# Attention phase: score and transpose PSUM buffers regrouped to three banks each, with per-tile evacuation and a wider row-minimum ring

A Trainium2 kernel in raw Bass, reviewed for correctness before it was run.

## The reference

~~~python
import numpy as np
import jax
import jax.numpy as jnp
def _softmax(x, axis=-1):
    return jax.nn.softmax(x, axis=axis)
def _gelu(x):
    return jax.nn.gelu(x, approximate=True)
def _silu(x):
    return jax.nn.silu(x)
def _sigmoid(x):
    return jax.nn.sigmoid(x)
def _layernorm(x, axis=-1, eps=1e-05):
    m = jnp.mean(x, axis=axis, keepdims=True)
    v = jnp.var(x, axis=axis, keepdims=True)
    return (x - m) / jnp.sqrt(v + eps)
def _scatter_add(tgt, idx, src, axis=0):
    return tgt.at[idx].add(src)
def _segment_sum(src, seg, n):
    return jax.ops.segment_sum(src, seg, n)
kernel_name = 'mk_cond_seq_d2_seqx_r4_04f29e'
def setup_inputs(seed: int=0):
    np.random.seed(seed)
    _w = jnp.asarray
    def _rec_inputs():
        import jax
        import jax.numpy as jnp
        _rk = jax.random.key(seed)
        x = -0.0002928 + 1 * jax.random.normal(jax.random.fold_in(_rk, 1), (8, 512, 256), jnp.float32)
        _lenS = 512 - jax.random.randint(jax.random.fold_in(_rk, 7), (8,), 0, max(1, 512 // 4) + 1, jnp.int32)
        _lenS2 = 512 - jax.random.randint(jax.random.fold_in(_rk, 8), (8,), 0, max(1, 512 // 4) + 1, jnp.int32)
        itok_B_0_7 = jax.random.randint(jax.random.fold_in(_rk, 11), (8,), 0, 8, jnp.int32)
        itok_B_34_63 = jax.random.randint(jax.random.fold_in(_rk, 13), (8,), 34, 64, jnp.int32)
        fside_Bx16xSxS_0 = -1.47943e-05 + 1.00017 * jax.random.normal(jax.random.fold_in(_rk, 14), (8, 16, 512, 512), jnp.float32)
        _validS = jnp.arange(512)[None, :] < _lenS[:, None]
        _validS2 = jnp.arange(512)[None, :] < _lenS2[:, None]
        _causal = jnp.tril(jnp.ones((512, 512), dtype=bool))
        mask_Bx1xSxS_bk0 = jnp.logical_not(jnp.broadcast_to(_validS[:, None, None, :], (8, 1, 512, 512)))
        return (x, itok_B_0_7, itok_B_34_63, fside_Bx16xSxS_0, mask_Bx1xSxS_bk0)
    x, itok_B_0_7, itok_B_34_63, fside_Bx16xSxS_0, mask_Bx1xSxS_bk0 = _rec_inputs()
    def _L0_cond_setup():
        import jax, jax.numpy as jnp
        import numpy as np
        E, H, I = (8, 256, 1024)
        B, S = (4, 256)
        LN_EPS = 1e-12
        key = jax.random.key(seed)
        ks = jax.random.split(key, 8)
        x = jax.random.normal(ks[0], (B, S, H), dtype=jnp.float32)
        expert_idx = jax.random.randint(ks[1], (B,), 0, E, dtype=jnp.int64)
        Wi = jax.random.normal(ks[2], (E, H, I), dtype=jnp.float32) * 0.02
        bi = jnp.zeros((E, I), dtype=jnp.float32)
        Wo = jax.random.normal(ks[3], (E, I, H), dtype=jnp.float32) * 0.02
        bo = jnp.zeros((E, H), dtype=jnp.float32)
        gamma = jnp.ones((E, H), dtype=jnp.float32)
        beta = jnp.zeros((E, H), dtype=jnp.float32)
        return {'input_tensor': x, 'expert_idx': expert_idx, 'Wi': Wi, 'bi': bi, 'Wo': Wo, 'bo': bo, 'gamma': gamma, 'beta': beta}
    _L0_cond_all = _L0_cond_setup()
    _L0_cond_in = {k: v for k, v in _L0_cond_all.items() if k in ('Wi', 'bi', 'Wo', 'bo', 'gamma', 'beta')}
    del _L0_cond_all
    def _L1_cond_setup():
        import jax, jax.numpy as jnp
        import numpy as np
        import math
        D_MODEL = 256
        N_HEAD = 16
        HEAD_DIM = D_MODEL // N_HEAD
        D_FF = 1024
        NUM_STEPS = 100.0
        RESCALE = 4000.0
        EPS = 1e-05
        def _sin_emb(t):
            half = D_MODEL // 2
            x = t.astype(jnp.float32) / NUM_STEPS * RESCALE
            freqs = jnp.exp(jnp.arange(half, dtype=jnp.float32) * (-math.log(10000.0) / (half - 1)))
            e = x[:, None] * freqs[None, :]
            return jnp.concatenate([jnp.sin(e), jnp.cos(e)], axis=-1)
        def _ln(x):
            m = jnp.mean(x, axis=-1, keepdims=True)
            v = jnp.var(x, axis=-1, keepdims=True)
            return (x - m) / jnp.sqrt(v + EPS)
        def _gelu2(x):
            return x * jax.nn.sigmoid(1.702 * x)
        key = jax.random.key(seed)
        ks = jax.random.split(key, 24)
        B, S, D, F = (4, 128, D_MODEL, D_FF)
        std = 0.02
        inp = {'src': jax.random.normal(ks[0], (B, S, D), dtype=jnp.float32), 'src_mask': jax.random.randint(ks[1], (B, 1, S, S), 0, 2).astype(bool), 'timestep': jax.random.randint(ks[2], (B,), 0, 100, dtype=jnp.int32), 'attention_bias': jax.random.normal(ks[3], (B, N_HEAD, S, S), dtype=jnp.float32), 'W_ada': jax.random.normal(ks[4], (D, 2 * D), dtype=jnp.float32) * std, 'b_ada': jnp.zeros((2 * D,), dtype=jnp.float32), 'Wq': jax.random.normal(ks[5], (D, D), dtype=jnp.float32) * std, 'bq': jnp.zeros((D,), dtype=jnp.float32), 'Wk': jax.random.normal(ks[6], (D, D), dtype=jnp.float32) * std, 'bk': jnp.zeros((D,), dtype=jnp.float32), 'Wv': jax.random.normal(ks[7], (D, D), dtype=jnp.float32) * std, 'bv': jnp.zeros((D,), dtype=jnp.float32), 'Wo': jax.random.normal(ks[8], (D, D), dtype=jnp.float32) * std, 'bo': jnp.zeros((D,), dtype=jnp.float32), 'W1': jax.random.normal(ks[9], (D, F), dtype=jnp.float32) * std, 'b1': jnp.zeros((F,), dtype=jnp.float32), 'W2': jax.random.normal(ks[10], (F, D), dtype=jnp.float32) * std, 'b2': jnp.zeros((D,), dtype=jnp.float32), 'g2': jnp.ones((D,), dtype=jnp.float32), 'beta2': jnp.zeros((D,), dtype=jnp.float32)}
        return inp
    _L1_cond_all = _L1_cond_setup()
    _L1_cond_in = {k: v for k, v in _L1_cond_all.items() if k in ('W_ada', 'b_ada', 'Wq', 'bq', 'Wk', 'bk', 'Wv', 'bv', 'Wo', 'bo', 'W1', 'b1', 'W2', 'b2', 'g2', 'beta2')}
    del _L1_cond_all
    return {'x': x, 'itok_B_0_7': itok_B_0_7, 'itok_B_34_63': itok_B_34_63, 'fside_Bx16xSxS_0': fside_Bx16xSxS_0, 'mask_Bx1xSxS_bk0': mask_Bx1xSxS_bk0, 'L0_cond_Wi': _L0_cond_in['Wi'], 'L0_cond_bi': _L0_cond_in['bi'], 'L0_cond_Wo': _L0_cond_in['Wo'], 'L0_cond_bo': _L0_cond_in['bo'], 'L0_cond_gamma': _L0_cond_in['gamma'], 'L0_cond_beta': _L0_cond_in['beta'], 'L1_cond_W_ada': _L1_cond_in['W_ada'], 'L1_cond_b_ada': _L1_cond_in['b_ada'], 'L1_cond_Wq': _L1_cond_in['Wq'], 'L1_cond_bq': _L1_cond_in['bq'], 'L1_cond_Wk': _L1_cond_in['Wk'], 'L1_cond_bk': _L1_cond_in['bk'], 'L1_cond_Wv': _L1_cond_in['Wv'], 'L1_cond_bv': _L1_cond_in['bv'], 'L1_cond_Wo': _L1_cond_in['Wo'], 'L1_cond_bo': _L1_cond_in['bo'], 'L1_cond_W1': _L1_cond_in['W1'], 'L1_cond_b1': _L1_cond_in['b1'], 'L1_cond_W2': _L1_cond_in['W2'], 'L1_cond_b2': _L1_cond_in['b2'], 'L1_cond_g2': _L1_cond_in['g2'], 'L1_cond_beta2': _L1_cond_in['beta2']}
def reference(x, itok_B_0_7, itok_B_34_63, fside_Bx16xSxS_0, mask_Bx1xSxS_bk0, L0_cond_Wi, L0_cond_bi, L0_cond_Wo, L0_cond_bo, L0_cond_gamma, L0_cond_beta, L1_cond_W_ada, L1_cond_b_ada, L1_cond_Wq, L1_cond_bq, L1_cond_Wk, L1_cond_bk, L1_cond_Wv, L1_cond_bv, L1_cond_Wo, L1_cond_bo, L1_cond_W1, L1_cond_b1, L1_cond_W2, L1_cond_b2, L1_cond_g2, L1_cond_beta2):
    import jax
    import jax.numpy as jnp
    def _L0_cond_ref(input_tensor, expert_idx, Wi, bi, Wo, bo, gamma, beta):
        import jax, jax.numpy as jnp
        import numpy as np
        E, H, I = (8, 256, 1024)
        B, S = (4, 256)
        LN_EPS = 1e-12
        Wi_b = Wi[expert_idx]
        bi_b = bi[expert_idx]
        Wo_b = Wo[expert_idx]
        bo_b = bo[expert_idx]
        g_b = gamma[expert_idx]
        be_b = beta[expert_idx]
        h = jax.nn.gelu(jnp.einsum('bsh,bhi->bsi', input_tensor, Wi_b) + bi_b[:, None, :], approximate=False)
        o = jnp.einsum('bsi,bih->bsh', h, Wo_b) + bo_b[:, None, :]
        r = o + input_tensor
        mu = jnp.mean(r, axis=-1, keepdims=True)
        var = jnp.mean(jnp.square(r - mu), axis=-1, keepdims=True)
        y = (r - mu) * jax.lax.rsqrt(var + LN_EPS)
        return y * g_b[:, None, :] + be_b[:, None, :]
    def _L1_cond_ref(src, src_mask, timestep, attention_bias, W_ada, b_ada, Wq, bq, Wk, bk, Wv, bv, Wo, bo, W1, b1, W2, b2, g2, beta2):
        import jax, jax.numpy as jnp
        import numpy as np
        import math
        D_MODEL = 256
        N_HEAD = 16
        HEAD_DIM = D_MODEL // N_HEAD
        D_FF = 1024
        NUM_STEPS = 100.0
        RESCALE = 4000.0
        EPS = 1e-05
        def _sin_emb(t):
            half = D_MODEL // 2
            x = t.astype(jnp.float32) / NUM_STEPS * RESCALE
            freqs = jnp.exp(jnp.arange(half, dtype=jnp.float32) * (-math.log(10000.0) / (half - 1)))
            e = x[:, None] * freqs[None, :]
            return jnp.concatenate([jnp.sin(e), jnp.cos(e)], axis=-1)
        def _ln(x):
            m = jnp.mean(x, axis=-1, keepdims=True)
            v = jnp.var(x, axis=-1, keepdims=True)
            return (x - m) / jnp.sqrt(v + EPS)
        def _gelu2(x):
            return x * jax.nn.sigmoid(1.702 * x)
        B, S, D = src.shape
        emb = jax.nn.silu(_sin_emb(timestep)) @ W_ada + b_ada
        scale, shift = jnp.split(emb[:, None, :], 2, axis=-1)
        x = _ln(src) * (1.0 + scale) + shift
        q = (x @ Wq + bq).reshape(B, S, N_HEAD, HEAD_DIM).transpose(0, 2, 1, 3)
        k = (x @ Wk + bk).reshape(B, S, N_HEAD, HEAD_DIM).transpose(0, 2, 1, 3)
        v = (x @ Wv + bv).reshape(B, S, N_HEAD, HEAD_DIM).transpose(0, 2, 1, 3)
        scores = jnp.einsum('bhqd,bhkd->bhqk', q / math.sqrt(HEAD_DIM), k)
        scores = scores + attention_bias
        scores = jnp.where(src_mask, -jnp.inf, scores.astype(jnp.float32))
        probs = jax.nn.softmax(scores, axis=-1).astype(v.dtype)
        ctx = jnp.einsum('bhqk,bhkd->bhqd', probs, v)
        ctx = ctx.transpose(0, 2, 1, 3).reshape(B, S, D)
        x = x + (ctx @ Wo + bo)
        h = _ln(x) * g2 + beta2
        ff = _gelu2(h @ W1 + b1) @ W2 + b2
        return x + ff
    x = _L0_cond_ref(x, itok_B_0_7, L0_cond_Wi, L0_cond_bi, L0_cond_Wo, L0_cond_bo, L0_cond_gamma, L0_cond_beta)
    x = _L1_cond_ref(x, mask_Bx1xSxS_bk0, itok_B_34_63, fside_Bx16xSxS_0, L1_cond_W_ada, L1_cond_b_ada, L1_cond_Wq, L1_cond_bq, L1_cond_Wk, L1_cond_bk, L1_cond_Wv, L1_cond_bv, L1_cond_Wo, L1_cond_bo, L1_cond_W1, L1_cond_b1, L1_cond_W2, L1_cond_b2, L1_cond_g2, L1_cond_beta2)
    return x
_drawn_inputs = setup_inputs
def setup_inputs(seed=0):
    import zlib
    import numpy as np
    out = dict(_drawn_inputs(seed))
    spreads = {'L0_cond_bi': (0.0, 0.1),
     'L0_cond_bo': (0.0, 0.1),
     'L0_cond_gamma': (1.0, 0.2),
     'L0_cond_beta': (0.0, 0.1),
     'L1_cond_b_ada': (0.0, 0.1),
     'L1_cond_bq': (0.0, 0.8),
     'L1_cond_bk': (0.0, 0.8),
     'L1_cond_bv': (0.0, 0.267),
     'L1_cond_bo': (0.0, 0.1),
     'L1_cond_b1': (0.0, 0.1),
     'L1_cond_b2': (0.0, 0.1),
     'L1_cond_g2': (1.0, 0.6),
     'L1_cond_beta2': (0.0, 0.676)}
    factors = {'fside_Bx16xSxS_0': 8.0, 'L1_cond_Wq': 8.0, 'L1_cond_Wk': 8.0}
    for name, (base, spread) in spreads.items():
        noise = np.random.default_rng([zlib.crc32(name.encode()), seed]).standard_normal(out[name].shape)
        drawn = base * np.exp(spread * noise) if base else spread * noise
        out[name] = jnp.asarray(drawn.astype(out[name].dtype))
    for name, factor in factors.items():
        out[name] = (out[name] * factor).astype(out[name].dtype)
    return out
~~~

## The kernel before

This version passed the check below.

Parts that the change does not touch are left out, as marked.

~~~python
from contextlib import ExitStack
import concourse.bass as bass
from concourse import mybir
F32 = mybir.dt.float32
F32R = mybir.dt.float32r
BF16 = mybir.dt.bfloat16
I32 = mybir.dt.int32
U8 = mybir.dt.uint8
ALU = mybir.AluOpType
ACT = mybir.ActivationFunctionType
AX = mybir.AxisListType
B, S, D, I, H, HD = 8, 512, 256, 1024, 16, 16
NT = S // 128
NK = D // 128
NM = I // 128
VW = HD + 1
NEG = -1.0e30
TERMS = [(0, 0), (0, 1), (1, 0), (1, 1), (0, 2), (2, 0)]
KR = HD * len(TERMS)
class Queue:
    def __init__(self, nc, ctx, name):
        self.nc, self.ctx, self.name = nc, ctx, name
        self.items = []
        self.phase()
    def phase(self):
        self.n = 0
        self.sem = self.ctx.enter_context(self.nc.semaphore(f"s_{self.name}{len(self.items)}"))
    def op(self, fn, *waits, inc=True):
        if inc:
            self.n += 1
        self.items.append((fn, [w for w in waits if w], (self.sem, 1) if inc else None))
        return (self.sem, self.n) if inc else None
    def dma(self, slot, out, in_, *waits, **kw):
# ... lines 34 to 36 left out
    def wait(self, *waits):
        self.items.append((None, [w for w in waits if w], None))
    def last(self):
        return (self.sem, self.n) if self.n else None
    def emit(self, eng):
        passed = {}
        for fn, waits, inc in self.items:
            for sem, v in waits:
                if passed.get(sem.name, 0) < v:
# ... lines 46 to 50 left out
            if inc:
                ins.then_inc(*inc)
def program(nc, x, x_t, itok, tstep, bias, mask, Wi, bi, Wo0, bo0, gam, bet, Wada, bada, Wq, bq, Wk, bk, Wv, bv,
            Wo, bo, W1, b1, W2, b2, g2, be2, ident, freqs, out):
    with ExitStack() as ctx:
        sp, pe, act, dve, pool = (Queue(nc, ctx, n) for n in ("sp", "pe", "act", "dve", "pool"))
        slots = []
        def slot(name):
            s = [ctx.enter_context(nc.semaphore(f"d_{name}")), 0]
            slots.append(s)
            return s
        def dram(name, shape, dt):
            return nc.dram_tensor(name, shape, dt, kind="Internal").ap()
# ... lines 64 to 70 left out
        def sbuf(stack, name, shape, dt=F32):
            return stack.enter_context(nc.sbuf_tensor(f"t_{name}", shape, dt))
# ... lines 73 to 83 left out
        def phase(body):
            with ExitStack() as st:
                body(st)
        def mm3(dst, pairs, *waits):
            todo = [(lh[a], rh[c]) for lh, rh in pairs for a, c in ((0, 0), (0, 1), (1, 0))]
            for n, (l, r) in enumerate(todo):
                end = n == len(todo) - 1
                t = pe.op(lambda e, l=l, r=r, n=n, end=end: e.matmul(dst, l, r, start=n == 0, stop=end),
                          *(waits if n == 0 else ()), inc=end)
            return t
        def rsqrt(v, y, a, hv, *waits):
            k = dve.op(lambda e: e.tensor_scalar(a.bitcast(I32), v.bitcast(I32), 1, None, ALU.arith_shift_right), *waits)
            t = dve.op(lambda e: e.tensor_scalar(hv, v, -0.5, None, ALU.mult), *waits)
            k = dve.op(lambda e: e.tensor_scalar(y.bitcast(I32), a.bitcast(I32), -1.0, 1597463007.0, ALU.mult, ALU.add), k)
            for _ in range(3):
# ... lines 99 to 102 left out
            return k
        def layernorm(src, dst, st, mv, sm, eps, t_src, *free):
            ks = []
            for t in range(NT):
# ... lines 107 to 125 left out
        def _(st):
            def sb(name, shape, dt=F32):
                return sbuf(st, name, shape, dt)
            psX = st.enter_context(nc.psum_tensor("psX", [128, NK, 512], F32))
            psH = [st.enter_context(nc.psum_tensor(f"psH{i}", [128, 512], F32)) for i in range(2)]
            psO = st.enter_context(nc.psum_tensor("psO", [128, NT, D], F32))
            psQ = [st.enter_context(nc.psum_tensor(f"psQ{i}", [128, 512], F32)) for i in range(2)]
# ... lines 133 to 178 left out
            def ix(b):
                return bass.ds(expert[b], 1)
            def dyn(sl, dst, src, *waits):
                sl[1] += 16
                sp.items.append((lambda e: e.dma_start(dst(), src()), [w for w in waits if w], (sl[0], 16)))
                return (sl[0], sl[1])
            def load_wi(b, *waits):
# ... lines 186 to 216 left out
            PI = 3.1415925
            for c in range(2):
                k = dve.op(lambda e, c=c: e.tensor_scalar(n_, e_, 0.15915494309189535, 0.25 * c, ALU.mult, ALU.add), k)
                k = dve.op(lambda e: e.tensor_scalar(n_, n_, 12582912.0, None, ALU.add), k)
                k = dve.op(lambda e: e.tensor_scalar(n_, n_, -12582912.0, None, ALU.add), k)
                k = dve.op(lambda e: e.scalar_tensor_tensor(out=r_, in0=n_, scalar=-6.28125, in1=e_, op0=ALU.mult, op1=ALU.add), k)
                k = dve.op(lambda e: e.scalar_tensor_tensor(out=r_, in0=n_, scalar=-0.0019350051879882812, in1=r_, op0=ALU.mult, op1=ALU.add), k)
                k = dve.op(lambda e: e.scalar_tensor_tensor(out=r_, in0=n_, scalar=-3.0199159819e-07, in1=r_, op0=ALU.mult, op1=ALU.add), k)
                if c:
                    k = dve.op(lambda e: e.tensor_scalar(r_, r_, 1.5707963267948966, None, ALU.add), k)
                k = dve.op(lambda e, c=c: e.tensor_scalar(sc_[c], r_, PI, -PI, ALU.min, ALU.max), k)
                t_sin.append(k)
            sn, ex = em[:, 5, :], em[:, 6, :]
            ta = act.op(lambda e: e.activation(sn, em[:, 4, :], ACT.Sin), *t_sin)
            ta2 = act.op(lambda e: e.activation(ex, sn, ACT.Exp, scale=-1.0), ta)
            k = dve.op(lambda e: e.tensor_scalar(ex, ex, 1.0, None, ALU.add), ta2)
            k = dve.op(lambda e: e.reciprocal(ex, ex), k)
            k = dve.op(lambda e: e.tensor_tensor(ex, ex, sn, ALU.mult), k)
# ... lines 235 to 237 left out
            t_silb = k2
            t_bad = dve.op(lambda e: e.tensor_scalar(bad[:, 0:D], bad[:, 0:D], 1.0, None, ALU.add), t_c)
            t_ss = {}
            for b in range(B):
                for c in range(2):
                    t = pe.op(lambda e, b=b, c=c: e.matmul(psQ[b % 2][:, :], silb[c][:, b, :], wad[:, c, :], start=c == 0, stop=c == 1),
                              t_silb, t_c, t_ss.get(b - 2), inc=c == 1)
                t_ss[b] = dve.op(lambda e, b=b: e.tensor_tensor(ss[:, b, :], psQ[b % 2][:, :], bad, ALU.add), t, t_bad)
            t_emb = t_ss[B - 1]
            t_w = {}
            for n in "qkv":
                src, hl = wstage[n][:, 0:NK, :], wsm[n]
                k = act.op(lambda e, hl=hl, src=src: e.activation(hl[0][:, :, :], src, ACT.Copy), t_c)
                t_w[n] = pool.op(lambda e, hl=hl, src=src: e.tensor_tensor(hl[1][:, :, :], src, hl[0][:, :, :].bitcast(F32), ALU.subtract), k)
            t_bq = dve.op(lambda e: e.tensor_scalar(bqk[:, 0, :], bqk[:, 0, :], 0.25, None, ALU.mult), t_c)
            t_one = dve.op(lambda e: e.memset(v17[:, :, :, HD:VW], 1.0))
            tk = {}
            def split_wi(b, *free):
                k = act.op(lambda e: e.activation(wi_s[0][:, :, :], wi_f[:, :, :], ACT.Copy), t_wi[b], *free)
                tk["wi", b] = pool.op(lambda e: e.tensor_tensor(wi_s[1][:, :, :], wi_f[:, :, :], wi_s[0][:, :, :].bitcast(F32), ALU.subtract), k, *free)
                if b + 1 < B:
                    t_wi[b + 1] = load_wi(b + 1, tk["wi", b])
            def split_wo(b, *free):
                k = act.op(lambda e: e.activation(wo_s[0][:, :, :], wo_f[:, :, :], ACT.Copy), t_wo[b], *free)
                tk["wo", b] = pool.op(lambda e: e.tensor_tensor(wo_s[1][:, :, :], wo_f[:, :, :], wo_s[0][:, :, :].bitcast(F32), ALU.subtract), k, *free)
                if b + 1 < B:
                    t_wo[b + 1] = load_wo(b + 1, tk["wo", b])
            def split_xt(b, *free):
                k = act.op(lambda e: e.activation(xT[0][:, :, :], xt[:, :, :], ACT.Copy), t_xt[b], *free)
                tk["xT", b] = dve.op(lambda e: e.tensor_tensor(xT[1][:, :, :], xt[:, :, :], xT[0][:, :, :].bitcast(F32), ALU.subtract), k)
                if b + 1 < B:
                    t_xt[b + 1] = load_xt(b + 1, tk["xT", b])
            def turn(src, dst, t_src, dst_free):
                for kk in range(NK):
                    for t in range(NT):
                        p = pe.op(lambda e, kk=kk, t=t: e.transpose(psX[:, kk, t * 128:(t + 1) * 128], src[:, t, kk * 128:(kk + 1) * 128], idf[:, :]),
                                  t_src, tk.get("psX"), t_idf, inc=(kk == NK - 1 and t == NT - 1))
                k = act.op(lambda e: e.activation(dst[0][:, :, :], psX[:, :, :], ACT.Copy), p, dst_free)
                tk["psX"] = dve.op(lambda e: e.tensor_tensor(dst[1][:, :, :], psX[:, :, :], dst[0][:, :, :].bitcast(F32), ALU.subtract), k)
                return tk["psX"]
            def hidden(b, side, steps):
                for m in range(NM):
                    ms = slice(m * 128, (m + 1) * 128)
                    p = mm3(psH[m % 2][:, :], [([w[:, kk, ms] for w in wi_s], [z[:, kk, :] for z in xT]) for kk in range(NK)],
                            tk["wi", b], tk["xT", b], tk.get(("gelu_ps", m % 2)))
                    f = hf[m % 3]
                    g = act.op(lambda e, m=m, f=f, b=b: e.activation(f[:, :], psH[m % 2][:, :], ACT.Gelu, bias=bis[b % 2][:, m:m + 1]),
                               p, t_sm[b], tk.get(("hf", m % 3)))
                    tk["gelu_ps", m % 2] = g
                    k = act.op(lambda e, m=m, f=f: e.activation(hT[0][:, m, :], f[:, :], ACT.Copy), g, tk.get(("O", b - 1)))
                    k = dve.op(lambda e, m=m, f=f: e.tensor_tensor(hT[1][:, m, :], f[:, :], hT[0][:, m, :].bitcast(F32), ALU.subtract), k)
                    tk["hf", m % 3] = k
# ... lines 290 to 293 left out
            def down(b, t):
                ts = slice(t * 128, (t + 1) * 128)
                tk["O", b] = mm3(psO[:, t, :], [([z[:, m, ts] for z in hT], [w[:, m, :] for w in wo_s]) for m in range(NM)],
                                 tk["hT", b], tk["wo", b], tk.get(("r1", b - 1)))
            def add_bo(b):
                tk["xb", b] = pool.op(lambda e: e.tensor_tensor(xb[b % 2][:, :, :], xs[b % 2][:, :, :], bc(ob[b % 2][:, 0, :], NT), ALU.add),
                                      t_x[b], t_sm[b], tk.get(("r1", b - 2)), t_w["v"])
            def norms(b):
                o = ob[b % 2]
                k = dve.op(lambda e: e.tensor_tensor(r1[:, :, :], psO[:, :, :], xb[b % 2][:, :, :], ALU.add), tk["xb", b], tk["O", b], t_w["k"])
                tk["r1", b] = k
                yield
                k = yield from layernorm(r1, y1, stt, mv, sm, 1e-12, k, t_w["q"])
                k = dve.op(lambda e: e.tensor_tensor(y1[:, :, :], y1[:, :, :], bc(o[:, 1, :], NT), ALU.mult), k, t_sm[b])
                yield
                k = pool.op(lambda e: e.tensor_tensor(y1[:, :, :], y1[:, :, :], bc(o[:, 2, :], NT), ALU.add), k)
                tk["small", b] = k
                yield
# ... lines 312 to 314 left out
                yield
                tk["x2", b] = pool.op(lambda e: e.tensor_tensor(z[:, :, :], z[:, :, :], bc(ss[:, b, D:2 * D], NT), ALU.add), k)
                if b + 2 < B:
                    t_x[b + 2] = load_x(b + 2, tk["r1", b])
                    t_sm[b + 2] = load_small(b + 2, tk["gelu", b], tk["small", b])
            d_p, d_v, d_x2 = [slot(f"p{i}") for i in range(2)], slot("v"), [slot(f"x2{i}") for i in range(2)]
            def qkv(b):
                for n, (w, scale) in enumerate((("q", 0.25), ("k", 1.0))):
                    for mt in range(NK):
                        ms = slice(mt * 128, (mt + 1) * 128)
                        p = mm3(psQ[mt][:, :], [([u[:, kk, ms] for u in wsm[w]], [z[:, kk, :] for z in x2T]) for kk in range(NK)],
                                t_w[w], tk["x2T", b], tk.get(("psQ", mt)), t_emb)
                        k = act.op(lambda e, mt=mt, n=n, scale=scale: e.activation(qf[n][:, mt, :], psQ[mt][:, :], ACT.Identity,
                                                                                   bias=bqk[:, n, mt:mt + 1], scale=scale),
                                   p, t_bq, tk.get(("qf", n)))
                        tk["psQ", mt] = k
                    pt, free = parts[n], tk.get(("parts", n))
                    k = dve.op(lambda e, pt=pt, n=n: e.tensor_copy(pt[:, 0, :, :], qf[n][:, :, :]), k, free)
                    k = pool.op(lambda e, pt=pt, n=n: e.tensor_tensor(qr[:, :, :], qf[n][:, :, :], pt[:, 0, :, :], ALU.subtract), k, tk.get("qr"))
                    tk["qf", n] = k
                    k = dve.op(lambda e, pt=pt: e.tensor_copy(pt[:, 1, :, :], qr[:, :, :]), k)
                    k = pool.op(lambda e, pt=pt: e.tensor_tensor(pt[:, 2, :, :], qr[:, :, :], pt[:, 1, :, :], ALU.subtract), k)
                    tk["qr"] = k
                    for c in range(3):
                        tk["parts", n] = sp.dma(d_p[n], sc_qk[b, n, c].rearrange("(k p) s -> p k s", p=128), pt[:, c, :, :], k)
                for half in range(2):
                    for t in (2 * half, 2 * half + 1):
                        ts = slice(t * 128, (t + 1) * 128)
                        p = mm3(psQ[half][:, (t % 2) * D:(t % 2 + 1) * D],
                                [([z[:, kk, ts] for z in x2T], [u[:, kk, :] for u in wsm["v"]]) for kk in range(NK)],
                                t_w["v"], tk.get(("psQ", half)))
                    for t in (2 * half, 2 * half + 1):
                        k = dve.op(lambda e, t=t, half=half: e.tensor_tensor(
                            v17[:, t, :, 0:HD], psQ[half][:, (t % 2) * D:(t % 2 + 1) * D].rearrange("p (h d) -> p h d", d=HD),
                            bvb[:, :].rearrange("p (h d) -> p h d", d=HD), ALU.add), p, tk.get("sv"), t_c)
                    tk["psQ", half] = k
                tk["V", b] = p
                tk["sv"] = sp.dma(d_v, rows(sc_v[b]), v17[:, :, :, :].rearrange("p t h v -> p t (h v)"), k, t_one)
                tk["sx2", b] = sp.dma(d_x2[b % 2], rows(sc_x2[b]), x2[b % 2][:, :, :], tk["x2", b])
            split_xt(0)
            split_wi(0)
            split_wo(0)
            side = iter(())
            for i in range(B + 1):
                if i < B:
                    add_bo(i)
                    hidden(i, side, 4)
                    if i + 1 < B:
                        split_xt(i + 1, tk["H", i])
                advance(side, 1000)
                if i < B:
                    for t in range(NT - 1):
                        down(i, t)
                    if i + 1 < B:
                        split_wi(i + 1, tk["H", i])
                if i >= 1:
                    tk["x2T", i - 1] = turn(x2[(i - 1) % 2], x2T, tk["x2", i - 1], tk.get(("V", i - 2)))
                if i < B:
                    down(i, NT - 1)
                if i >= 1:
                    qkv(i - 1)
                if i + 1 < B:
                    split_wo(i + 1, tk["O", i])
                if i < B:
                    side = norms(i)
        barrier()
        @phase
        def _(st):
            def sb(name, shape, dt=F32):
                return sbuf(st, name, shape, dt)
            NB, NP = 6, 6
            psS = [st.enter_context(nc.psum_tensor(f"psS{i}", [128, 512], F32)) for i in range(2)]
            psT = [st.enter_context(nc.psum_tensor(f"psT{i}", [128, 2, NT, 128], F32)) for i in range(2)]
            psV = st.enter_context(nc.psum_tensor("psV", [128, 512], F32))
            psC = st.enter_context(nc.psum_tensor("psC", [128, NT, 4, 32], F32))
            bt = [sb(f"bt{i}", [128, NT, S]) for i in range(NB)]
            pt = [sb(f"pt{i}", [128, NT, S]) for i in range(NP)]
            qs = [sb(f"qs{i}", [KR, 8, S], BF16) for i in range(2)]
            ks = [sb(f"ks{i}", [KR, 8, S], BF16) for i in range(2)]
            vs = [sb(f"vs{i}", [128, NT, H, VW]) for i in range(2)]
            mk = [sb(f"mk{i}", [128, NT, S], U8) for i in range(2)]
            mb = [sb(f"mb{i}", [128, NT, S], BF16) for i in range(2)]
            na = [sb(f"na{i}", [128, NT]) for i in range(2)]
            nm = sb("nm", [128, 8])
            cv = sb("cv", [128, 512])
            den = sb("den", [128, NT, 4])
            cx = [sb(f"cx{i}", [128, NT, D]) for i in range(2)]
            d_b = [slot(f"b{i}") for i in range(NB)]
            d_q = [slot(f"q{i}") for i in range(2)]
            d_m = [slot(f"m{i}") for i in range(2)]
            d_o = [slot(f"o{i}") for i in range(2)]
            N = B * H * NT
            tk = {}
            t_vz = dve.op(lambda e: e.memset(psV[:, :], 0.0))
            def load_qk(n):
                b, half = divmod(n, 2)
                free = tk.get(("QK", 32 * (n - 1) - 1))
                for dst, w in ((qs, 0), (ks, 1)):
                    for i, c in enumerate(TERMS):
                        src = sc_qk[b, w, c[w]].rearrange("(h d) s -> d h s", d=HD)[:, 8 * half:8 * half + 8, :]
                        tk["qs", n] = sp.dma(d_q[n % 2], dst[n % 2][i * HD:(i + 1) * HD, :, :], src, free)
            def load_batch(b):
                free = [tk.get(("PV", 4 * (b - 1) - 1)), tk.get(("mb", b - 2)), tk.get(("na", b - 2))]
                sp.dma(d_m[b % 2], vs[b % 2][:, :, :, :].rearrange("p t h v -> p t (h v)"), rows(sc_v[b]), *free)
                tk["vm", b] = sp.dma(d_m[b % 2], mk[b % 2][:, :, :], rows(mask[b]), *free)
            def read_mask(b, t):
                tk["mb", b] = dve.op(lambda e: e.tensor_scalar(mb[b % 2][:, t, :], mk[b % 2][:, t, :], NEG, None, ALU.mult),
                                     tk["vm", b], tk.get(("QK", 64 * (b - 1) - 1)), tk.get(("M", 16 * (b - 1) - 1)), tk.get(("M", 16 * (b - 1) - 2)))
                k = dve.op(lambda e: e.tensor_reduce(na[b % 2][:, t:t + 1], mk[b % 2][:, t, :], AX.X, ALU.min), tk["vm", b], tk.get(("C", 4 * (b - 1) - 1)))
                tk["na", b] = dve.op(lambda e: e.tensor_scalar(na[b % 2][:, t:t + 1], na[b % 2][:, t:t + 1], -1.0, 1.0, ALU.mult, ALU.add), k)
            def load_bias(u):
                tk["bt", u] = sp.dma(d_b[u % NB], bt[u % NB][:, :, :], rows(bias[u // H, u % H]), tk.get(("T", 4 * (u - NB) + 3)))
            def on_pool(u):
                return u % 4 != 3
            def add_mask(u):
                t, m = bt[u % NB], mb[u // H % 2]
                tk["M", u] = pool.op(lambda e: e.tensor_tensor(t[:, :, :], t[:, :, :], m[:, :, :], ALU.add), tk["bt", u], tk["mb", u // H])
            def scores(n):
                u, t = divmod(n, NT)
                b, h = divmod(u, H)
                g = u // 8 % 2
                ts = slice(t * 128, (t + 1) * 128)
                if not on_pool(u):
                    pe.op(lambda e: e.matmul(psS[n % 2][:, :], idb[:, :], mb[b % 2][:, t, :], start=True, stop=False),
                          tk["mb", b], tk.get(("max", n - 2)), t_idb, inc=False)
                tk["QK", n] = pe.op(lambda e: e.matmul(psS[n % 2][:, :], qs[g][:, h % 8, ts], ks[g][:, h % 8, :], start=on_pool(u), stop=True),
                                    tk["qs", u // 8], tk.get(("max", n - 2)))
                s = bt[u % NB][:, t, :]
                tk["max", n] = dve.op(lambda e: e.tensor_tensor_reduce(s, psS[n % 2][:, :], s, -1.0, 3.0e38, ALU.add, ALU.min,
                                                                       nm[:, n % 8:n % 8 + 1]),
                                      tk["QK", n], tk["bt", u], tk.get(("M", u)), tk.get(("exp", n - 8)))
                tk["exp", n] = act.op(lambda e: e.activation(s, s, ACT.Exp, bias=nm[:, n % 8:n % 8 + 1], scale=-1.0), tk["max", n])
            def turn_p(n):
                u, t = divmod(n, NT)
                j = n // 2
                for kk in range(NT):
                    tk["T", n] = pe.op(lambda e, kk=kk: e.transpose(psT[j % 2][:, n % 2, kk, :], bt[u % NB][:, t, kk * 128:(kk + 1) * 128], idf[:, :]),
                                       tk["exp", n], tk.get(("E", j - 2)), inc=kk == NT - 1)
            def evac(j):
                u, t = divmod(2 * j, NT)
                q = act if j % 5 in (0, 2, 4) else dve
                dst = pt[u % NP][:, :, t * 128:(t + 2) * 128].rearrange("p k (a q) -> p a k q", a=2)
                src = psT[j % 2][:, :, :, :]
                if q is act:
                    f = lambda e: e.activation(dst, src, ACT.Copy)
                else:
                    f = lambda e: e.tensor_copy(dst, src)
                tk["E", j] = q.op(f, tk["T", 2 * j + 1], tk.get(("PV", u // 4 - 1 if u % 4 >= NP - 4 else u // 4 - 2)) if u >= NP else None)
                tk["Es", u] = tk.get(("Es", u), []) + [tk["E", j]]
            def context(gi):
                b, hg = divmod(gi, 4)
                for kk in range(NT):
                    for g in range(4):
                        u = 4 * gi + g
                        tk["PV", gi] = pe.op(lambda e, kk=kk, g=g, u=u: e.matmul(
                            psV[32 * g:32 * g + VW, :], vs[b % 2][:, kk, u % H, :], pt[u % NP][:, kk, :],
                            start=kk == 0, stop=kk == NT - 1),
                            *tk["Es", u], tk["vm", b], tk.get(("cv", gi - 1)), t_vz, inc=(kk == NT - 1 and g == 3))
                tk["cv", gi] = act.op(lambda e: e.activation(cv[:, :], psV[:, :], ACT.Copy), tk["PV", gi], tk.get(("CT", gi - 1)))
            def finish(gi):
                b, hg = divmod(gi, 4)
                for t in range(NT):
                    p = pe.op(lambda e, t=t: e.transpose(psC[:, t, :, :].rearrange("p a c -> p (a c)"), cv[:, t * 128:(t + 1) * 128], idf[:, :]),
                              tk["cv", gi], tk.get(("C", gi - 1)), inc=t == NT - 1)
                tk["CT", gi] = p
                nb = na[b % 2][:, :].unsqueeze(2).broadcast_to([128, NT, 4])
                k = dve.op(lambda e: e.tensor_tensor(den[:, :, :], psC[:, :, :, HD], nb, ALU.mult), p, tk["na", b], tk.get(("C", gi - 1)))
                k = dve.op(lambda e: e.reciprocal(den[:, :, :], den[:, :, :]), k)
                k = dve.op(lambda e: e.tensor_tensor(den[:, :, :], den[:, :, :], nb, ALU.mult), k)
                dst = cx[b % 2][:, :, 64 * hg:64 * hg + 64].rearrange("p t (g d) -> p t g d", d=HD)
                tk["C", gi] = dve.op(lambda e: e.tensor_tensor(dst, psC[:, :, :, 0:HD], den[:, :, :].unsqueeze(3).broadcast_to([128, NT, 4, HD]), ALU.mult),
                                     k, tk.get(("so", b - 2)))
                if hg == 3:
                    tk["so", b] = sp.dma(d_o[b % 2], rows(sc_c[b]), cx[b % 2][:, :, :], tk["C", gi])
            load_qk(0)
            load_batch(0)
            for t in range(NT):
                read_mask(0, t)
            LAG = 3
            nextb = nextm = 0
            for n in range(N + 40):
                while nextb < min(B * H, n // NT + NB) and (nextb < NB or ("T", 4 * (nextb - NB) + 3) in tk):
                    load_bias(nextb)
                    nextb += 1
                while nextm < min(B * H, n // NT + 3, nextb) and ("mb", nextm // H) in tk:
                    if on_pool(nextm):
                        add_mask(nextm)
                    nextm += 1
                if n < N and n % 32 == 4 and n // 32 + 1 < 2 * B:
                    load_qk(n // 32 + 1)
                if n < N and n % 64 == 28 and n // 64 + 1 < B:
                    load_batch(n // 64 + 1)
                if n < N and n // 64 + 1 < B and n % 64 in (46, 48, 50, 52):
                    read_mask(n // 64 + 1, n % 64 // 2 - 23)
                if n < N:
                    scores(n)
                m = n - LAG
                if 0 <= m < N:
                    turn_p(m)
                    if m % 2:
                        evac(m // 2)
                m = n - LAG - 2
                if 0 <= m < N and m % 16 == 15:
                    context(m // 16)
                m = n - LAG - 4
                if 0 <= m < N and m % 16 == 15:
                    finish(m // 16)
        barrier()
        @phase
        def _(st):
            def sb(name, shape, dt=F32):
                return sbuf(st, name, shape, dt)
            psX = st.enter_context(nc.psum_tensor("psX2", [128, NK, 512], F32))
            psH = [st.enter_context(nc.psum_tensor(f"psH2{i}", [128, 512], F32)) for i in range(2)]
            psO = st.enter_context(nc.psum_tensor("psO2", [128, NT, D], F32))
            psA = st.enter_context(nc.psum_tensor("psA2", [128, NT, D], F32))
            cs = [sb(f"cc{i}", [128, NT, D]) for i in range(2)]
            xs = [sb(f"cx2{i}", [128, NT, D]) for i in range(2)]
            x3 = [sb(f"x3{i}", [128, NT, D]) for i in range(2)]
            hl = [sb(f"hl{i}", [128, NT, D]) for i in range(2)]
            os_ = [sb(f"os{i}", [128, NT, D]) for i in range(2)]
            cT = [sb(f"cT{n}", [128, NK, S], F32R) for n in "hl"]
            lT = [sb(f"lT{n}", [128, NK, S], F32R) for n in "hl"]
            hf = [sb(f"chf{i}", [128, S]) for i in range(3)]
            hT = [sb(f"chT{n}", [128, NM, S], F32R) for n in "hl"]
            ws = {"o": (Wo, NK, D), "1": (W1, NK, I), "2": (W2, NM, D)}
            wf = {n: sb(f"cwf{n}", [128, k, w]) for n, (_, k, w) in ws.items()}
            wl = {n: [sb(f"cw{n}{p}", [128, k, w], F32R) for p in "hl"] for n, (_, k, w) in ws.items()}
            b1c = sb("b1c", [128, NM])
            rb = sb("rb", [128, 4, D])
            stt, mv, sm = sb("cstt", [128, NT, 6]), sb("cmv", [128, NT, 2]), sb("csm", [128, 4, NT])
            d_c = slot("cc")
            for n, (w, k, wd) in ws.items():
                sp.dma(d_c, wf[n][:, :, :], w.rearrange("(k p) n -> p k n", p=128))
            sp.dma(d_c, b1c[:, :], b1)
            for n, a in enumerate((bo, g2, be2, b2)):
                t_c = sp.dma(d_c, rb[:, n, :], a.rearrange("(a n) -> a n", a=1).broadcast_to([128, D]))
            d_l, d_out = [slot(f"cl{i}") for i in range(2)], [slot(f"out{i}") for i in range(2)]
            tk, t_w = {}, {}
            def load(b, *waits):
                sp.dma(d_l[b % 2], cs[b % 2][:, :, :], rows(sc_c[b]), *waits)
                tk["ld", b] = sp.dma(d_l[b % 2], xs[b % 2][:, :, :], rows(sc_x2[b]), *waits)
            load(0)
            load(1)
            for n in ws:
                k = act.op(lambda e, n=n: e.activation(wl[n][0][:, :, :], wf[n][:, :, :], ACT.Copy), t_c)
                t_w[n] = dve.op(lambda e, n=n: e.tensor_tensor(wl[n][1][:, :, :], wf[n][:, :, :], wl[n][0][:, :, :].bitcast(F32), ALU.subtract), k)
            def turn(src, dst, t_src, dst_free):
                for kk in range(NK):
                    for t in range(NT):
                        p = pe.op(lambda e, kk=kk, t=t: e.transpose(psX[:, kk, t * 128:(t + 1) * 128], src[:, t, kk * 128:(kk + 1) * 128], idf[:, :]),
                                  t_src, tk.get("psX"), inc=(kk == NK - 1 and t == NT - 1))
                k = act.op(lambda e: e.activation(dst[0][:, :, :], psX[:, :, :], ACT.Copy), p, dst_free)
                k = dve.op(lambda e: e.tensor_tensor(dst[1][:, :, :], psX[:, :, :], dst[0][:, :, :].bitcast(F32), ALU.subtract), k)
                tk["psX"] = k
                return k
            def norms(b):
                k = dve.op(lambda e: e.tensor_tensor(x3[b % 2][:, :, :], psA[:, :, :], xs[b % 2][:, :, :], ALU.add),
                           tk["xb", b], tk["A", b], tk.get(("out", b - 2)))
                tk["x3", b] = k
# ... lines 575 to 579 left out
                yield
                tk["h", b] = pool.op(lambda e: e.tensor_tensor(h[:, :, :], h[:, :, :], bc(rb[:, 2, :], NT), ALU.add), k)
                tk["x3b", b] = pool.op(lambda e: e.tensor_tensor(x3[b % 2][:, :, :], x3[b % 2][:, :, :], bc(rb[:, 3, :], NT), ALU.add), tk["ln", b])
                if b + 2 < B:
                    load(b + 2, tk["cT", b], tk["x3", b])
            def turn_c(b):
                tk["cT", b] = turn(cs[b % 2], cT, tk["ld", b], tk.get(("A", b - 1)))
                tk["xb", b] = pool.op(lambda e: e.tensor_tensor(xs[b % 2][:, :, :], xs[b % 2][:, :, :], bc(rb[:, 0, :], NT), ALU.add), tk["ld", b], t_c)
            def project(b):
                for t in range(NT):
                    ts = slice(t * 128, (t + 1) * 128)
                    p = mm3(psA[:, t, :], [([z[:, kk, ts] for z in cT], [u[:, kk, :] for u in wl["o"]]) for kk in range(NK)],
                            tk["cT", b], t_w["o"], tk.get(("x3", b - 1)))
                tk["A", b] = p
            def turn_l(b):
                tk["lT", b] = turn(hl[b % 2], lT, tk["h", b], tk.get(("H", b - 1)))
            def up(b, m):
                ms = slice(m * 128, (m + 1) * 128)
                p = mm3(psH[m % 2][:, :], [([w[:, kk, ms] for w in wl["1"]], [z[:, kk, :] for z in lT]) for kk in range(NK)],
                        t_w["1"], tk["lT", b], tk.get(("g", m % 2)))
                f = hf[m % 3]
                g = act.op(lambda e: e.activation(f[:, :], psH[m % 2][:, :], ACT.Gelu_apprx_sigmoid, bias=b1c[:, m:m + 1]),
                           p, t_c, tk.get(("hf", m % 3)))
                tk["g", m % 2] = g
                k = act.op(lambda e: e.activation(hT[0][:, m, :], f[:, :], ACT.Copy), g, tk.get(("O", b - 1)))
                k = dve.op(lambda e: e.tensor_tensor(hT[1][:, m, :], f[:, :], hT[0][:, m, :].bitcast(F32), ALU.subtract), k)
                tk["hf", m % 3] = k
                tk["H", b] = p
                tk["hT", b] = k
            def down(b, t):
                ts = slice(t * 128, (t + 1) * 128)
                tk["O", b] = mm3(psO[:, t, :], [([z[:, m, ts] for z in hT], [w[:, m, :] for w in wl["2"]]) for m in range(NM)],
                                 tk["hT", b], t_w["2"], tk.get(("out", b - 1)))
            def store(b):
                k = dve.op(lambda e: e.tensor_tensor(os_[b % 2][:, :, :], psO[:, :, :], x3[b % 2][:, :, :], ALU.add),
                           tk["O", b], tk["x3b", b], tk.get(("so", b - 2)))
                tk["out", b] = k
# ... lines 617 to 639 left out
        sp.wait(*[(s[0], s[1]) for s in slots if s[1]])
        block = ctx.enter_context(nc.Block())
        @block.sync
        def _(e):
            sp.emit(e)
        @block.tensor
        def _(e):
            pe.emit(e)
        @block.scalar
        def _(e):
            act.emit(e)
        @block.vector
        def _(e):
# ... lines 653 to 656 left out
_INS = ["x", "itok_B_0_7", "itok_B_34_63", "fside_Bx16xSxS_0", "mask_Bx1xSxS_bk0",
# ... lines 658 to 661 left out
_COLS = ["L0_cond_bi", "L1_cond_bq", "L1_cond_bk", "L1_cond_b1"]
def kernel(**inputs):
    import numpy as np
    import concourse.bacc as bacc
    from concourse.bass_utils import run_bass_kernel_spmd as run
    nc = bacc.Bacc("TRN2", target_bir_lowering=False, num_devices=1)
    arrays, args = {}, []
    def give(name, a):
        arrays[name] = a
        args.append(nc.dram_tensor(name, a.shape, mybir.dt.from_np(a.dtype), kind="ExternalInput").ap())
# ... lines 672 to 680 left out
    args.insert(1, nc.dram_tensor("in_x_t", a.shape, F32, kind="ExternalInput").ap())
# ... lines 682 to 684 left out
    args.append(nc.dram_tensor("out_0", (B, S, D), F32, kind="ExternalOutput").ap())
# ... lines 686 to 689 left out
~~~

## The change

The attention phase spends its eight PSUM banks differently. The score buffers go from two to three, so the PE can run further ahead of the Vector engine, and the transposed probabilities move from two double-bank buffers to three single-bank ones. Each 128-row tile is now evacuated separately, one loop trip after its transposes, with three of every five copies on the Scalar engine. The ring of per-row minima grows from 8 to 16 columns so that it does not limit the deeper pipeline.

~~~diff
--- before.py
+++ after.py
@@ -381,11 +381,11 @@
         @phase
         def _(st):
             def sb(name, shape, dt=F32):
                 return sbuf(st, name, shape, dt)
-            NB, NP = 6, 6
-            psS = [st.enter_context(nc.psum_tensor(f"psS{i}", [128, 512], F32)) for i in range(2)]
-            psT = [st.enter_context(nc.psum_tensor(f"psT{i}", [128, 2, NT, 128], F32)) for i in range(2)]
+            NB, NP, NS, NTB = 6, 6, 3, 3
+            psS = [st.enter_context(nc.psum_tensor(f"psS{i}", [128, 512], F32)) for i in range(NS)]
+            psT = [st.enter_context(nc.psum_tensor(f"psT{i}", [128, NT, 128], F32)) for i in range(NTB)]
             psV = st.enter_context(nc.psum_tensor("psV", [128, 512], F32))
             psC = st.enter_context(nc.psum_tensor("psC", [128, NT, 4, 32], F32))
             bt = [sb(f"bt{i}", [128, NT, S]) for i in range(NB)]
             pt = [sb(f"pt{i}", [128, NT, S]) for i in range(NP)]
@@ -394,9 +394,9 @@
             vs = [sb(f"vs{i}", [128, NT, H, VW]) for i in range(2)]
             mk = [sb(f"mk{i}", [128, NT, S], U8) for i in range(2)]
             mb = [sb(f"mb{i}", [128, NT, S], BF16) for i in range(2)]
             na = [sb(f"na{i}", [128, NT]) for i in range(2)]
-            nm = sb("nm", [128, 8])
+            nm = sb("nm", [128, 16])
             cv = sb("cv", [128, 512])
             den = sb("den", [128, NT, 4])
             cx = [sb(f"cx{i}", [128, NT, D]) for i in range(2)]
             d_b = [slot(f"b{i}") for i in range(NB)]
@@ -434,34 +434,31 @@
                 b, h = divmod(u, H)
                 g = u // 8 % 2
                 ts = slice(t * 128, (t + 1) * 128)
                 if not on_pool(u):
-                    pe.op(lambda e: e.matmul(psS[n % 2][:, :], idb[:, :], mb[b % 2][:, t, :], start=True, stop=False),
-                          tk["mb", b], tk.get(("max", n - 2)), t_idb, inc=False)
-                tk["QK", n] = pe.op(lambda e: e.matmul(psS[n % 2][:, :], qs[g][:, h % 8, ts], ks[g][:, h % 8, :], start=on_pool(u), stop=True),
-                                    tk["qs", u // 8], tk.get(("max", n - 2)))
+                    pe.op(lambda e: e.matmul(psS[n % NS][:, :], idb[:, :], mb[b % 2][:, t, :], start=True, stop=False),
+                          tk["mb", b], tk.get(("max", n - NS)), t_idb, inc=False)
+                tk["QK", n] = pe.op(lambda e: e.matmul(psS[n % NS][:, :], qs[g][:, h % 8, ts], ks[g][:, h % 8, :], start=on_pool(u), stop=True),
+                                    tk["qs", u // 8], tk.get(("max", n - NS)))
                 s = bt[u % NB][:, t, :]
-                tk["max", n] = dve.op(lambda e: e.tensor_tensor_reduce(s, psS[n % 2][:, :], s, -1.0, 3.0e38, ALU.add, ALU.min,
-                                                                       nm[:, n % 8:n % 8 + 1]),
-                                      tk["QK", n], tk["bt", u], tk.get(("M", u)), tk.get(("exp", n - 8)))
-                tk["exp", n] = act.op(lambda e: e.activation(s, s, ACT.Exp, bias=nm[:, n % 8:n % 8 + 1], scale=-1.0), tk["max", n])
+                tk["max", n] = dve.op(lambda e: e.tensor_tensor_reduce(s, psS[n % NS][:, :], s, -1.0, 3.0e38, ALU.add, ALU.min,
+                                                                       nm[:, n % 16:n % 16 + 1]),
+                                      tk["QK", n], tk["bt", u], tk.get(("M", u)), tk.get(("exp", n - 16)))
+                tk["exp", n] = act.op(lambda e: e.activation(s, s, ACT.Exp, bias=nm[:, n % 16:n % 16 + 1], scale=-1.0), tk["max", n])
             def turn_p(n):
                 u, t = divmod(n, NT)
-                j = n // 2
                 for kk in range(NT):
-                    tk["T", n] = pe.op(lambda e, kk=kk: e.transpose(psT[j % 2][:, n % 2, kk, :], bt[u % NB][:, t, kk * 128:(kk + 1) * 128], idf[:, :]),
-                                       tk["exp", n], tk.get(("E", j - 2)), inc=kk == NT - 1)
-            def evac(j):
-                u, t = divmod(2 * j, NT)
-                q = act if j % 5 in (0, 2, 4) else dve
-                dst = pt[u % NP][:, :, t * 128:(t + 2) * 128].rearrange("p k (a q) -> p a k q", a=2)
-                src = psT[j % 2][:, :, :, :]
-                if q is act:
-                    f = lambda e: e.activation(dst, src, ACT.Copy)
+                    tk["T", n] = pe.op(lambda e, kk=kk: e.transpose(psT[n % NTB][:, kk, :], bt[u % NB][:, t, kk * 128:(kk + 1) * 128], idf[:, :]),
+                                       tk["exp", n], tk.get(("E", n - NTB)), inc=kk == NT - 1)
+            def evac(n):
+                u, t = divmod(n, NT)
+                dst, src = pt[u % NP][:, :, t * 128:(t + 1) * 128], psT[n % NTB][:, :, :]
+                if n % 5 in ON_ACT:
+                    q, f = act, lambda e: e.activation(dst, src, ACT.Copy)
                 else:
-                    f = lambda e: e.tensor_copy(dst, src)
-                tk["E", j] = q.op(f, tk["T", 2 * j + 1], tk.get(("PV", u // 4 - 1 if u % 4 >= NP - 4 else u // 4 - 2)) if u >= NP else None)
-                tk["Es", u] = tk.get(("Es", u), []) + [tk["E", j]]
+                    q, f = dve, lambda e: e.tensor_copy(dst, src)
+                tk["E", n] = q.op(f, tk["T", n], tk.get(("PV", u // 4 - 1 if u % 4 >= NP - 4 else u // 4 - 2)) if u >= NP else None)
+                tk["Es", u] = tk.get(("Es", u), []) + [tk["E", n]]
             def context(gi):
                 b, hg = divmod(gi, 4)
                 for kk in range(NT):
                     for g in range(4):
@@ -489,9 +486,9 @@
             load_qk(0)
             load_batch(0)
             for t in range(NT):
                 read_mask(0, t)
-            LAG = 3
+            LAG, ELAG, ON_ACT = 3, 1, (0, 2, 4)
             nextb = nextm = 0
             for n in range(N + 40):
                 while nextb < min(B * H, n // NT + NB) and (nextb < NB or ("T", 4 * (nextb - NB) + 3) in tk):
                     load_bias(nextb)
@@ -510,14 +507,15 @@
                     scores(n)
                 m = n - LAG
                 if 0 <= m < N:
                     turn_p(m)
-                    if m % 2:
-                        evac(m // 2)
-                m = n - LAG - 2
+                m = n - LAG - ELAG
+                if 0 <= m < N:
+                    evac(m)
+                m = n - LAG - ELAG - 1
                 if 0 <= m < N and m % 16 == 15:
                     context(m // 16)
-                m = n - LAG - 4
+                m = n - LAG - ELAG - 3
                 if 0 <= m < N and m % 16 == 15:
                     finish(m // 16)
         barrier()
         @phase
~~~

## The check

The check is the build for the chip, then a run in the instruction-level simulator with its race detector on. The run must end, and the outputs must be finite and agree with the reference within bounds. The ways it can end:

A. it passes
B. a data race: two accesses to the same memory (SBUF, PSUM or DRAM) that nothing orders, a PSUM bank conflict among them
C. a semaphore race: a wait that different increments can meet, or an increment or clear that is not ordered with a wait and can change what the wait sees
D. deadlock or hang: instructions wait on each other for ever, whether the build finds the cycle, the simulator stops, or the run times out
E. NaN or inf turns up in an output or on the way
F. wrong values: finite, but they differ from the reference by more than the check allows
G. a read of memory that was never written or still holds another tile's data, or an access out of bounds
H. the build refuses the kernel: no space, an operand or instruction that the hardware rules do not allow, or a check of the builder such as low-precision accumulation
I. the chip stops the program with an error

## The review, before the run

**PSUM space.** Each `psS` buffer is 512 fp32, which is 2 KiB or one bank. Each new `psT` is 4·128 fp32, also one bank. `psV` and `psC` take one bank each. The total is 3 + 3 + 1 + 1 = 8, the bank count in the Trainium skill's "PSUM — Partial Sum Buffer". The old split was 2 + 4 + 1 + 1. Every buffer fills whole banks, so no two share one.

**psS.** PE writes `psS[n % NS]` and DVE reads it in `max n`. Both the mask matmul and the score matmul wait on `tk.get(("max", n - NS))`, the previous reader of that bank. Modulus and distance are both 3, and the key was set three trips earlier.

**psT, the place that deserves the least trust.** A `tk.get` whose key is not yet recorded drops its wait silently, so the order of recording matters.
- `turn_p(m)` runs at trip m+3 and asks for `E(m-3)`.
- `evac(m-3)` runs at trip (m-3)+4 = m+1, two trips earlier, so the key exists.
- `evac(m)` at trip m+4 needs `T m`, recorded at trip m+3.
- Each bank has exactly one evacuating instruction, on ACT or DVE, and the next transposes into that bank wait on that token.

No PE write can meet a read in the same bank.

**pt reuse.** Tile u overwrites tile u-6, last read by group (u-6)//4.
- For u = 4g+2 or 4g+3 that is g-1, and for 4g or 4g+1 it is g-2. The expression in `evac` gives the same.
- The tightest case is u = 4g+2. Its first evacuation is at trip 16g+12, while `context(g-1)` was recorded at trip 16g+4.
- At u = 6 the first evacuation is trip 28, and `PV 0` was recorded at trip 20.

**Es.** The list now holds four tokens per u, on two engines' semaphores. `context(gi)` runs at trip 16gi+20. The last evacuation of its group, tile 16gi+15, is at trip 16gi+19. All sixteen are present and PE waits on all of them.

**nm.** The tile is 16 columns, indexed `n % 16`. DVE waits `("exp", n - 16)` before rewriting a column, and ACT waits `max n` before reading it. The three places agree.

**bt.** `load_bias` still waits on `T(4(u-NB)+3)`. That implies exp, max and the mask add for the tile. LAG is unchanged, so the key is recorded in time.

**context and finish.** They still run at m = n-5 and m = n-7, as before. Waits for `psV`, `cv`, `psC`, `den` and `cx` are untouched. The reload points of `qs`, `vs`, `mk`, `mb` and `na` do not use the removed waits for ordering.

**Deadlock.** Every wait names a token from an instruction queued earlier in program creation order, and each engine runs its list in that order. No cycle can form. The loop runs to N+39, while the last `finish` is at N+6.

**Semaphores.** N = 512.
- PE still counts 512 + 512 + 32 + 32 = 1088 increments.
- DVE rises to about 940 and ACT to about 850, both below PE's count, which already passed.
- Each compute semaphore has one in-order incrementing engine, and DMA slots are unchanged.

**Shapes and meaning.** Source `psT[n % NTB][:, :, :]` and destination `pt[...][:, :, t*128:(t+1)*128]` are both [128, 4, 128] with (kk, q) order. This is the old 4-D mapping with the pair axis removed. Four transposes fill the bank before it is read, so nothing unwritten is read.

**Python scoping.** `ON_ACT` is assigned before `evac` is first called. `q, f = act, lambda e: ...` parses as a pair. `dst`, `src`, `n`, `u` and `t` belong to one call, and `kk` is a default argument.

**SBUF and numerics.** `nm` grows by 32 bytes per partition in a phase of about 160 KiB. The arithmetic is unchanged; only the engine that copies some fp32 tiles differs.

Chances: A 94%, B 2%, C 0.5%, D 1%, E 0.5%, F 1%, G 0.5%, H 0.5%, I 0%.
Forecast: A

## The result

The version passed the check.

## Which parts matter

Each of these was run through the same check:

- the change without its part at lines 398 to 398 (from `nm = sb("nm", [128, 8])`) of the kernel before: was refused by the build ("IndexError: slice (Some(8), Some(9), None) for dimension 1 is out of range [0, 8] for [128, 8] /   line 646, in program: @block.scalar /   line 648, in _: act.emit(e)")
- the change without its part at lines 438 to 463 (from `pe.op(lambda e: e.matmul(psS[n % 2][:, :], idb[:, :], mb[b % 2][:, t, `) of the kernel before: was refused by the build ("IndexError: too many indices for AP: access pattern is 3-dimensional, but 4 were indexed /   line 381, in program: @phase /   line 86, in phase: body(st)")

## Why

The pass rests on modulus and wait distance moving together in the PSUM rings, and on tokens existing when they are asked for. The second matters because `op` filters with `[w for w in waits if w]`. A `tk.get` that comes too early removes its wait without an error.

**psS.** PE writes `psS[n % NS]` and DVE reads it in `max n`. Both matmuls carry `tk.get(("max", n - NS))`, which is the last reader of that bank, recorded three trips earlier.

This wait is needed for the first tiles. `scores(n)` follows `turn_p(n-4)` in PE order, and that call waits on `exp n-4`, which implies only `max n-4`. For n = 3 to 6 a distance of four with three banks would leave the read of tile n-3 unordered against the PE write (not run). From n = 7 on, `turn_p(n-4)` also waits on `E(n-7)`, which is queued at trip n-3 behind `max n-3` on DVE or `exp n-3` on ACT, so the order then holds without the direct wait.

**psT.** PE writes `psT[n % NTB]`, and one instruction reads each bank, on ACT or DVE. `turn_p(m)` runs at trip m+3 and asks for `("E", n - NTB)`, that is `E(m-3)`, which was recorded at trip m+1.

The limit is close. With ELAG = 3, `evac(m-3)` would fall in trip m+3, and `turn_p` is called before `evac` within a trip. Every such wait would vanish, and PE could overwrite a bank still being copied (not run). ELAG = 2 would still record the key in time.

**Es.** `context(gi)` unpacks whatever list exists, so a short list would also fail quietly. Tile 16gi+15 is evacuated at trip 16gi+19 and `context(gi)` runs at 16gi+20, so all sixteen tokens are present. Running `context` two trips earlier would omit the token of tile 16gi+15 (not run).

**pt.** The tightest reuse is u = 4g+2, which waits on `PV g-1`. Its first evacuation is at trip 16g+12, and that token was recorded at 16g+4.

**nm.** The `% 16` indices need the wider declaration, and one run decides this. With `nm = sb("nm", [128, 8])` the build refused slice 8 to 9 from `act.emit(e)`; `n % 16` first gives 8 at n = 8.

The ring was not holding the order by itself. `max n` waits on `QK n`, which follows PE's wait on `exp n-4`. ACT runs in order, so `exp n-8` was already finished by then. Eight columns with the old indices would therefore be ordered too (not run).

**PSUM space and shape.** The banks sum to 3 + 3 + 1 + 1 = 8. Keeping the pair axis in three `psT` buffers would need eleven (not run).

The second run, with the old functions and the new allocations, was refused because four indices met a 3-D access pattern. The printed trace points to the phase body rather than to an engine's `emit`. That fits `src = psT[j % 2][:, :, :, :]` in the old `evac`, which is evaluated at once, while the index in `turn_p` sits inside a lambda.

**What is not settled.** Both partial runs stopped at build over shapes, so neither tests an ordering. That the waits are sufficient rests on the full pass and the counts above. No run shows whether the deeper buffering made the kernel faster.

## On a chip

The simulator pass gives no time on the chip, and no hardware run is shown. The change doubles the evacuations from 256 to 512, each with its own semaphore increment on ACT or DVE. The Trainium skill's "VectorE: DVE Perf Modes" warns that dense on-completion increments from several engines can deadlock on trn2; whether this kernel's rate reaches that point rests on nothing shown.

## The review in hindsight

The forecast was right. The deciding step was to treat a missing `tk.get` key as a lost wait and then compare trips: "`evac(m-3)` runs at trip (m-3)+4 = m+1, two trips earlier, so the key exists." Together with the `psS` and `pt` waits, the full `Es` list and the eight-bank sum, that covered the PSUM buffers and the `pt` tiles that this change touches.

The paragraph on `nm` found its three places consistent, and the run with the eight-column tile shows that the index has to fit the declared size. The review credited the direct `("exp", n - 16)` wait with protecting the columns. It did not notice that PE's earlier wait in `turn_p(n-4)` already orders them, so the wider ring neither adds nor removes any real ordering. The verdict does not depend on this.

The sentence that the reload points "do not use the removed waits for ordering" was asserted without quoting a line. The direct waits in `load_qk`, `load_batch` and `read_mask` on `QK`, `PV`, `M`, `mb`, `na` and `C` would have supported it.

## What to carry to other kernels

When a ring of buffers changes depth, check that the declared size, the index modulus and the wait distance all move together; here a tile left at the old size was refused by the build. In a builder where a missing token silently drops its wait, count the trip that records each token against the trip that asks for it, including the call order within one trip. Re-add the PSUM banks: the Trainium skill's "PSUM — Partial Sum Buffer" gives eight of 2 KiB per partition.
